# A change to a kernel

A Trainium2 kernel in Tile for eight cores. Each change is traced through the code before it is run; then its result is given, and at the end why.

## The inputs

From the reference program:

~~~python
kernel_name = 'mk_xattn_ffn_d1_seqx_r8_1ece05'
~~~

The reference program's inputs, by name, type and shape, before any split over the cores:

~~~text
x: bfloat16 [16, 256, 128]
ctx_768: bfloat16 [16, 64, 96]
L0_xattn_Wq: bfloat16 [128, 128]
L0_xattn_bq: bfloat16 [128]
L0_xattn_Wk: bfloat16 [96, 128]
L0_xattn_bk: bfloat16 [128]
L0_xattn_Wv: bfloat16 [96, 128]
L0_xattn_bv: bfloat16 [128]
L0_xattn_Wo: bfloat16 [128, 128]
L0_xattn_bo: bfloat16 [128]
L0_ffn_gate_w: bfloat16 [64, 128]
L0_ffn_gate_bias: bfloat16 [64]
L0_ffn_eg_w: bfloat16 [64, 64, 128]
L0_ffn_eu_w: bfloat16 [64, 64, 128]
L0_ffn_ed_w: bfloat16 [64, 128, 64]
L0_ffn_sg_w: bfloat16 [128, 128]
L0_ffn_su_w: bfloat16 [128, 128]
L0_ffn_sd_w: bfloat16 [128, 128]
~~~

## The kernel

This version passes the check below.

~~~python
import contextlib
import ml_dtypes
import numpy as np
import concourse.bass as bass
from concourse import mybir
from concourse.libnrt import PhysicalAddress, get_dma_mask_from_physical, logical_to_physical_core_id
BF = mybir.dt.bfloat16
F32 = mybir.dt.float32
I32 = mybir.dt.int32
ACT = mybir.ActivationFunctionType
ALU = mybir.AluOpType
AX = mybir.AxisListType
ENG = mybir.EngineType
RG = [list(range(8))]
SHARD = ("core_a", "core_b", "hbm")
SCALE = 1.0 / float(np.sqrt(8.0))
NFIX = 8
NLATE = 32 - NFIX
POOL = (0, 1, 2, 3, 4)
CACT = (5, 6, 7)
NEX = 6
LIMIT = 60.0
SAFE = "the value is a sum of one-hot products with a table of valid offsets"
def input_shard_spec():
    return {
        "x": (SHARD, None, None),
        "ctx_768": (SHARD, None, None),
        "L0_ffn_eg_w": (SHARD, None, None),
        "L0_ffn_eu_w": (SHARD, None, None),
        "L0_ffn_ed_w": (SHARD, None, None),
    }
C_SEL, C_ONE, C_M4, C_IO, C_TL, C_TU, C_EC, C_H, C_END = 0, 256, 320, 324, 388, 452, 516, 518, 534
def _consts():
    c = np.zeros((128, C_END), np.float32)
    for r in range(4):
        for hh in range(4):
            pp, s2 = divmod(hh, 2)
            o = C_SEL + pp * 128 + s2 * 64
            c[32 * r + hh, o : o + 64] = -1.0
    for p in range(128):
        s2 = p // 64
        for pp in range(2):
            o = C_ONE + pp * 32 + pp * 16 + s2 * 8
            c[p, o : o + 8] = 1.0
        c[p, C_M4 + (p % 32) // 8] = 1.0
        c[p, C_H + p // 8] = 1.0
    c[:, C_IO : C_IO + 64] = np.arange(64)[None]
    e = np.arange(64)
    c[:64, C_TL : C_TL + 64] = e[None, :] < e[:, None]
    c[:64, C_TU : C_TU + 64] = e[:, None] < e[None, :]
    c[:64, C_EC] = 128 * e
    c[:, C_EC + 1] = 1.0
    return c.astype(ml_dtypes.bfloat16)
def bc(ap, dim, n):
    shape = list(ap.shape)
    shape[dim] = n
    return ap.broadcast_to(shape)
def kernel(tc, ins, outs):
    nc = tc.nc
    out = outs[0]
    const_d = nc.inline_tensor(_consts(), name="kconst")
    ident_d = nc.inline_tensor(np.eye(128).astype(ml_dtypes.bfloat16), name="kident")
    x, ctx = ins["x"], ins["ctx_768"]
    with tc.sbuf_pool(name="sb", bufs=1) as sb:
        nc.scalar.preload_act_table_set("natural_log_exp_and_others")
        xs = sb.tile([128, 2, 2, 128], BF, name="xs")
        gu_raw = sb.tile([128, 8, 128], BF, name="gu_raw")
        d_raw = sb.tile([128, 8, 64], BF, name="d_raw")
        ctx_s = sb.tile([128, 96], BF, name="ctx_s")
        cst = sb.tile([128, C_END], BF, name="cst")
        idt = sb.tile([128, 128], BF, name="idt")
        bqf = sb.tile([128, 1], F32, name="bqf")
        wq = sb.tile([128, 128], BF, name="wq")
        wk = sb.tile([96, 128], BF, name="wk")
        wv = sb.tile([96, 128], BF, name="wv")
        wo = sb.tile([128, 128], BF, name="wo")
        bqk = sb.tile([128, 2], BF, name="bqk")
        rows = sb.tile([1, 2, 128], BF, name="rows")
        sh_raw = sb.tile([128, 3, 128], BF, name="sh_raw")
        gw_raw = sb.tile([64, 128], BF, name="gw_raw")
        gb = sb.tile([128, 64], BF, name="gb")
        gbc = sb.tile([64, 1], BF, name="gbc")
        sp = nc.sync.dma_start
        sp(out=xs[:].rearrange("p b j h -> p b (j h)"), in_=x.rearrange("b (p j) h -> p b (j h)", j=2))
        sp(out=idt[:], in_=ident_d[:, :])
        sp(out=ctx_s[:], in_=ctx.rearrange("b s c -> (b s) c"))
        sp(out=wk[:], in_=ins["L0_xattn_Wk"][:, :])
        sp(out=wq[:], in_=ins["L0_xattn_Wq"][:, :])
        sp(out=gu_raw[0:64], in_=ins["L0_ffn_eg_w"].rearrange("e i h -> i e h"))
        sp(out=gu_raw[64:128], in_=ins["L0_ffn_eu_w"].rearrange("e i h -> i e h"))
        sp(out=wv[:], in_=ins["L0_xattn_Wv"][:, :])
        sp(out=d_raw[:], in_=ins["L0_ffn_ed_w"].rearrange("e h i -> h e i"))
        sp(out=wo[:], in_=ins["L0_xattn_Wo"][:, :])
        sp(out=rows[:, 1], in_=ins["L0_xattn_bo"].rearrange("(o p) -> o p", o=1))
        sp(out=gw_raw[:], in_=ins["L0_ffn_gate_w"][:, :])
        for i, n in enumerate(("sg", "su", "sd")):
            sp(out=sh_raw[:, i], in_=ins[f"L0_ffn_{n}_w"][:, :])
        po = nc.gpsimd.dma_start
        po(out=cst[:], in_=const_d[:, :])
        po(out=bqk[:, 1:2], in_=ins["L0_xattn_bk"].rearrange("(p o) -> p o", o=1))
        po(out=bqk[:, 0:1], in_=ins["L0_xattn_bq"].rearrange("(p o) -> p o", o=1))
        po(out=rows[:, 0], in_=ins["L0_xattn_bv"].rearrange("(o p) -> o p", o=1))
        po(out=gb[:], in_=bc(ins["L0_ffn_gate_bias"].rearrange("(o e) -> o e", o=1), 0, 128))
        po(out=gbc[:], in_=ins["L0_ffn_gate_bias"].rearrange("(p o) -> p o", o=1))
        ident = idt[:]
        eps = sb.tile([128, 1], F32, name="eps")
        nc.vector.memset(eps[:], 1e-5)
        zer = sb.tile([128, 512], BF, name="zer")
        nc.vector.memset(zer[:], 0.0)
        ones1 = sb.tile([1, 128], BF, name="ones1")
        nc.vector.memset(ones1[:], 1.0)
        vbd = sb.tile([128, 2, 8, 32], BF, name="vbd")
        nc.vector.memset(vbd[:], 0.0)
        combT = sb.tile([128, 512], BF, name="combT")
        nc.vector.memset(combT[64:128], 0.0)
        ex = sb.tile([128, NFIX, 2, 64], BF, name="ex")
        nc.vector.memset(ex[64:128], 0.0)
        exl = sb.tile([128, NEX, 2, 64], BF, name="exl")
        nc.vector.memset(exl[64:128], 0.0)
        prm2 = sb.tile([128, 48], BF, name="prm2")
        nc.vector.memset(prm2[64:128], 0.0)
        biasp = sb.tile([128, 64], F32, name="biasp")
        my_gu = sb.tile([128, 1024], BF, name="my_gu")
        my_d = sb.tile([128, 1024], BF, name="my_d")
        all_gu = sb.tile([128, 8, 1024], BF, name="all_gu")
        all_d = sb.tile([128, 8, 1024], BF, name="all_d")
        w_gu = sb.tile([128, NFIX, 2, 2, 64], BF, name="w_gu")
        w_gul = sb.tile([128, NLATE, 2, 2, 64], BF, name="w_gul")
        w_d = [sb.tile([128, 128], BF, name=f"w_d{j}") for j in range(NFIX)]
        w_dl = sb.tile([128, NLATE, 128], BF, name="w_dl")
        shT = sb.tile([128, 448], BF, name="shT")
        x2h = sb.tile([128, 512], BF, name="x2h")
        res = sb.tile([128, 512], BF, name="res")
        got = [sb.tile([128, 512], BF, name=f"got{r}") for r in range(1, 8)]
        cnt_i = sb.tile([1, 2], I32, name="cnt_i")
        late_i = sb.tile([1, 48], I32, name="late_i")
        rank = sb.tile([64, 1], F32, name="rank")
        agu = all_gu[:].rearrange("p r f -> p (r f)")
        ad = all_d[:].rearrange("p r f -> p (r f)")
        def gather_gu(w, off, j, s2):
            return nc.gpsimd.tensor_copy(w[:, j, :, s2], agu[:, bass.ds(off, 128)].rearrange("p (g i) -> p g i", g=2))
        def gather_d(w, off, j, s2):
            ps = slice(64 * s2, 64 * s2 + 64)
            return nc.gpsimd.tensor_copy((w[j][ps] if isinstance(w, list) else w[ps, j]), ad[ps, bass.ds(off, 128)])
        def fetch_d(w, off, j, s2):
            ps = slice(64 * s2, 64 * s2 + 64)
            return nc.sync.dma_start(out=(w[j][ps] if isinstance(w, list) else w[ps, j]), in_=ad[ps, bass.ds(off, 128)])
        with tc.psum_pool(name="px", bufs=1) as px, tc.sbuf_pool(name="sm", bufs=1) as sm, tc.manual_schedule(engines={ENG.PE, ENG.Activation, ENG.DVE, ENG.SP, ENG.Pool}):
            def ring(shape, dt, name):
                return px.tile(shape, dt, name=name, tag="s", bufs=4)
            def one(tag, shape, dt, name):
                return px.tile(shape, dt, name=name, tag=tag, bufs=1)
            V, A, T = nc.vector, nc.scalar, nc.tensor
            x2 = px.tile([128, 4, 128], F32, name="x2")
            x2f = x2[:].rearrange("p t h -> p (t h)")
            def half(b):
                return slice(256 * b, 256 * b + 256)
            def ln_tiles(n, name):
                return [sb.tile([128, n] + sfx, F32, name=k + name) for k, sfx in (("st", [6]), ("mv", [2]), ("rs", []))]
            def rstd(rs, mv):
                A.activation(rs[:], mv[:, :, 1], ACT.Ln, bias=eps[:])
                A.activation(rs[:], rs[:], ACT.Exp, scale=-0.5)
            def warm(tag, n, cols=512):
                junk = ring([128, 512], F32, "junk") if tag == "s" else one(tag, [128, 512], F32, "junk")
                for _ in range(n):
                    T.matmul(junk[:, 0:cols], zer[:, 0:128], zer[:, 0:cols], start=True, stop=True)
            xn = sb.tile([128, 4, 128], BF, name="xn")
            xT = sb.tile([128, 512], BF, name="xT")
            qT = sb.tile([128, 512], BF, name="qT")
            kT = sb.tile([128, 2, 64], BF, name="kT")
            cT = sb.tile([96, 2, 2, 64], BF, name="cT")
            kbd = sb.tile([128, 2, 4, 64], BF, name="kbd")
            ln1 = [ln_tiles(2, f"a{b}") for b in range(2)]
            xT_ps = [None, None]
            q_ps = [None, None]
            def stats(b):
                st, mv, _ = ln1[b]
                for j in range(2):
                    V.bn_stats(st[:, j], xs[:, b, j])
                for j in range(2):
                    V.bn_aggr(mv[:, j], st[:, j])
            def norm(b, j):
                _, mv, rs = ln1[b]
                V.tensor_scalar(xn[:, 2 * b + j], xs[:, b, j], mv[:, j, 0:1], rs[:, j : j + 1], ALU.subtract, ALU.mult)
            def x_T(b):
                xT_ps[b] = ring([128, 256], BF, "xT_ps")
                for j in range(2):
                    T.transpose(xT_ps[b][:, 128 * j : 128 * j + 128], xn[:, 2 * b + j], ident)
            def q_mm(b):
                q_ps[b] = ring([128, 256], F32, "q_ps")
                T.matmul(q_ps[b][:], wq[:], xT[:, half(b)], start=True, stop=True)
            def k_bd(b):
                (G if b else V).tensor_tensor(kbd[:, b], bc(kT[:, b].unsqueeze(1), 1, 4), bc(cst[:, C_M4 : C_M4 + 4].unsqueeze(2), 2, 64), ALU.mult)
            G = nc.gpsimd
            gbf = sb.tile([64, 1], F32, name="gbf")
            r_gt = sb.tile([64, 64], F32, name="r_gt")
            r_eq = sb.tile([64, 64], F32, name="r_eq")
            prm = sb.tile([64, 64], BF, name="prm")
            ix_i = sb.tile([1, 64], I32, name="ix_i")
            rk = sb.tile([64, 1], F32, name="rk")
            stack = contextlib.ExitStack()
            G.tensor_copy(bqf[:], bqk[:, 0:1])
            cc = stack.enter_context(tc.collective(replica_groups=RG, shared_outs=[all_gu[:], all_d[:]], sems=2))
            qk_m = sb.tile([128, 3], F32, name="qk_m")
            qk_b = sb.tile([128, 1], BF, name="qk_b")
            bnd = sb.tile([1, 1], F32, name="bnd")
            bnd_i = sb.tile([1, 1], I32, name="bnd_i")
            def amax(i, ap):
                V.tensor_reduce(qk_m[:, i : i + 1], ap, AX.X, ALU.max, apply_absolute_value=True)
            warm("moe", 6)
            stats(0)
            cT_ps = one("r", [96, 128], BF, "cT_ps")
            T.transpose(cT_ps[:], ctx_s[:], ident)
            rstd(*ln1[0][:0:-1])
            A.copy(cT[:], bc(cT_ps[:].rearrange("c (b s) -> c b s", b=2).unsqueeze(2), 2, 2))
            stats(1)
            rstd(*ln1[1][:0:-1])
            T.matmul(x2f, ident, xs[:].rearrange("p b j h -> p (b j h)"), start=True, stop=True, skip_group_check=True)
            k_ps = one("c", [128, 2, 64], F32, "k_ps")
            T.matmul(k_ps[:], wk[:], cT[:, :, 0], start=True, stop=True)
            A.activation(kT[:], k_ps[:], ACT.Identity, bias=bqk[:, 1:2])
            norm(0, 0)
            norm(0, 1)
            x_T(0)
            warm("moe", 1)
            norm(1, 0)
            V.tensor_copy(xT[:, half(0)], xT_ps[0][:])
            norm(1, 1)
            q_mm(0)
            x_T(1)
            A.activation(qT[:, half(0)], q_ps[0][:], ACT.Identity, bias=bqk[:, 0:1])
            k_bd(0)
            k_bd(1)
            G.tensor_copy(gbf[:], gbc[:])
            G.tensor_scalar(r_gt[:], gb[0:64], gbf[:], None, ALU.is_gt)
            G.tensor_scalar(r_eq[:], gb[0:64], gbf[:], None, ALU.is_equal)
            amax(2, kT[:].rearrange("p b s -> p (b s)"))
            V.tensor_copy(xT[:, half(1)], xT_ps[1][:])
            tp = one("moe", [128, 8, 128], BF, "tp")
            for e in range(8):
                T.transpose(tp[:, e], gu_raw[:, e], ident)
            q_mm(1)
            amax(0, qT[:, half(0)])
            V.tensor_scalar(qT[:, half(1)], q_ps[1][:], bqf[:], None, ALU.add)
            V.tensor_copy(my_gu[:], tp[:].rearrange("p e f -> p (e f)"))
            amax(1, qT[:, half(1)])
            V.scalar_tensor_tensor(qk_b[:], qk_m[:, 0:1], qk_m[:, 1:2], qk_m[:, 2:3], ALU.max, ALU.mult)
            pT = sb.tile([128, 2, 4, 2, 256], BF, name="pT")
            def scores_T(b, r, m=None):
                rr = slice(32 * r, 32 * r + 32)
                e_ps = ring([128, 2, 256], F32, "e_ps")
                for pp in range(2):
                    T.matmul(e_ps[:, pp], kbd[rr, b, 2 * pp : 2 * pp + 2].rearrange("p h k -> p (h k)"), qT[rr, half(b)], start=True, stop=m is None, tile_position=(32 * r, 0))
                    if m is not None:
                        T.matmul(e_ps[:, pp], cst[rr, C_SEL + 128 * pp : C_SEL + 128 * pp + 128], m[rr, half(b)], start=False, stop=True, tile_position=(32 * r, 0))
                A.activation(pT[:, b, r], e_ps[:], ACT.Exp, scale=SCALE)
            for r in range(3):
                scores_T(0, r)
            warm("r", 2)
            scores_T(0, 3)
            scores_T(1, 0)
            v_ps = one("c", [128, 2, 128], F32, "v_ps")
            for b in range(2):
                T.matmul(v_ps[:, b], cT[:, b].rearrange("c u s -> c (u s)"), wv[:], start=True, stop=False)
                T.matmul(v_ps[:, b], ones1[:], rows[:, 0], start=False, stop=True)
            cc.remote_dma_broadcast_einops(all_gu[:], my_gu[:], remote_sem=cc.sems[0], repeat="R p f -> S p R f")
            G.tensor_tensor(r_eq[:], r_eq[:], cst[0:64, C_TL : C_TL + 64], ALU.mult)
            G.tensor_tensor(r_eq[:], r_eq[:], r_gt[:], ALU.add)
            G.tensor_scalar(biasp[:], gb[:], 0.5, None, ALU.add)
            scores_T(1, 1)
            bd_ps = one("r", [1, 16], F32, "bd_ps")
            T.matmul(bd_ps[:, 0:16], qk_b[:], cst[:, C_H : C_H + 16], start=True, stop=True)
            def v_bd(b):
                vv = v_ps[:, b].rearrange("k (r q d) -> k r q d", r=4, q=4)
                vb = vbd[:, b].rearrange("k p c -> k (p c)").rearrange("k (r z) -> k r z", r=4)
                for s2 in range(2):
                    ps = slice(64 * s2, 64 * s2 + 64)
                    for pp in range(2):
                        o = pp * 48 + s2 * 8
                        V.tensor_copy(vb[ps, :, o : o + 8], vv[ps, :, 2 * pp + s2])
            scores_T(1, 2)
            scores_T(1, 3)
            tp2 = one("moe", [128, 8, 128], BF, "tp2")
            for e in range(8):
                for s2 in range(2):
                    T.transpose(tp2[64 * s2 : 64 * s2 + 64, e], d_raw[:, e], ident)
            v_bd(0)
            V.tensor_reduce(bnd[:], bd_ps[:, 0:16], AX.X, ALU.max)
            V.tensor_scalar(bnd_i[:], bnd[:], LIMIT / SCALE, None, ALU.is_gt)
            v_bd(1)
            sT_ps = one("r", [128, 448], BF, "sT_ps")
            for i in range(3):
                T.transpose(sT_ps[:, 128 * i : 128 * i + 128], sh_raw[:, i], ident)
            T.transpose(sT_ps[:, 384:448], gw_raw[:], idt[0:64, 0:64])
            _, (big,) = nc.values_load_multi_w_load_instructions(bnd_i[0:1, 0:1], min_val=0, max_val=1, skip_runtime_bounds_check_because=SAFE)
            with tc.If(big > 0):
                m_sb = sb.tile([128, 4, 4, 32], BF, name="m_sb")
                mT = sb.tile([128, 512], BF, name="mT")
                V.memset(m_sb[:], 0.0)
                for b in range(2):
                    for r in range(4):
                        rr = slice(32 * r, 32 * r + 32)
                        s_ps = ring([128, 2, 256], F32, "s_ps")
                        for j in range(2):
                            t = 2 * b + j
                            T.matmul(s_ps[:, j], qT[rr, 128 * t : 128 * t + 128], kbd[rr, b].rearrange("p h k -> p (h k)"), start=True, stop=True, tile_position=(32 * r, 0))
                        V.tensor_reduce(m_sb[:, 2 * b : 2 * b + 2, r, 0:4], s_ps[:].rearrange("p j (h k) -> p j h k", h=4), AX.X, ALU.max)
                    mT_ps = ring([128, 256], BF, "mT_ps")
                    for j in range(2):
                        T.transpose(mT_ps[:, 128 * j : 128 * j + 128], m_sb[:, 2 * b + j].rearrange("p r c -> p (r c)"), ident)
                    A.copy(mT[:, half(b)], mT_ps[:])
                    for r in range(4):
                        scores_T(b, r, mT)
            at = sb.tile([128, 512], BF, name="at")
            rd = sb.tile([128, 512], F32, name="rd")
            xn2 = sb.tile([128, 4, 128], BF, name="xn2")
            ln2 = [ln_tiles(2, f"b{b}") for b in range(2)]
            hold = {}
            def attend_mm(b):
                den_ps = ring([128, 256], F32, "den_ps")
                for pp in range(2):
                    for r in range(4):
                        T.matmul(den_ps[32 * r : 32 * r + 32], cst[:, C_ONE + 32 * pp : C_ONE + 32 * pp + 32], pT[:, b, r, pp], start=(pp == 0), stop=(pp == 1), tile_position=(0, 32 * r))
                return den_ps
            def attend_v(b):
                od_ps = one("c" if b == 0 else "moe", [128, 256], F32, "od_ps")
                for pp in range(2):
                    for r in range(4):
                        T.matmul(od_ps[32 * r : 32 * r + 32], vbd[:, b, 2 * r + pp], pT[:, b, r, pp], start=(pp == 0), stop=(pp == 1), tile_position=(0, 32 * r))
                return od_ps
            def attend_ln(b, den_ps):
                A.activation(rd[:, half(b)], den_ps[:], ACT.Ln)
            def attend_rd(b):
                A.activation(rd[:, half(b)], rd[:, half(b)], ACT.Exp, scale=-1.0)
            def attend(b, od_ps):
                V.tensor_tensor(at[:, half(b)], od_ps[:], rd[:, half(b)], ALU.mult)
            def x2_add(b):
                for t in (2 * b, 2 * b + 1):
                    T.matmul(x2[:, t], at[:, 128 * t : 128 * t + 128], wo[:], start=False, stop=True, skip_group_check=True)
            def ln2_stats(b):
                st, mv, rs = ln2[b]
                for j in range(2):
                    V.bn_stats(st[:, j], x2[:, 2 * b + j])
                for j in range(2):
                    V.bn_aggr(mv[:, j], st[:, j])
                rstd(rs, mv)
            def xn2_op(b, j):
                _, mv, rs = ln2[b]
                V.tensor_scalar(xn2[:, 2 * b + j], x2[:, 2 * b + j], mv[:, j, 0:1], rs[:, j : j + 1], ALU.subtract, ALU.mult)
            with stack:
                V.tensor_reduce(rank[:], r_eq[:], AX.X, ALU.add)
                V.tensor_scalar(prm[:], cst[0:64, C_IO : C_IO + 64], rank[:], None, ALU.is_equal)
                V.tensor_copy(my_d[:], tp2[:].rearrange("p e f -> p (e f)"))
                V.tensor_scalar(rk[:], rank[:], float(2 * NFIX), None, ALU.is_ge)
                A.copy(shT[:], sT_ps[:])
                den = [attend_mm(b) for b in range(2)]
                od = [attend_v(0)]
                od.append(attend_v(1))
                ix_ps = one("r", [1, 64], F32, "ix_ps")
                T.matmul(ix_ps[:], cst[0:64, C_EC : C_EC + 1], prm[:], start=True, stop=True)
                for b in range(2):
                    attend_ln(b, den[b])
                for b in range(2):
                    attend_rd(b)
                attend(0, od[0])
                for t in range(4):
                    T.matmul(x2[:, t], ones1[:], rows[:, 1], start=False, stop=True, skip_group_check=True)
                warm("s", 1)
                x2_add(0)
                attend(1, od[1])
                V.tensor_copy(ix_i[:], ix_ps[:])
                x2_add(1)
                ln2_stats(0)
                ln2_stats(1)
                xn2_op(0, 0)
                xn2_op(0, 1)
                xn2_op(1, 0)
                A.preload_act_table_set("silu_and_others")
                warm("c", 4)
                cc.remote_dma_broadcast_einops(all_d[:], my_d[:], remote_sem=cc.sems[1], repeat="R p f -> S p R f")
                nc.gpsimd.tensor_copy(ex[0:64], bc(prm[:, 0 : 2 * NFIX].rearrange("p (j s) -> p j s", s=2).unsqueeze(3), 3, 64))
                cc.wait_inc(cc.sems[0], 16, acquire=[all_gu[:]])
                cc.wait_inc(cc.sems[1], 16, acquire=[all_d[:]])
            th = sb.tile([128, 4, 64], F32, name="th")
            sc = sb.tile([128, 4, 64], F32, name="sc")
            gm = sb.tile([128, 4, 8], F32, name="gm")
            g8 = sb.tile([128, 4, 8], F32, name="g8")
            gk = sb.tile([128, 4, 8], F32, name="gk")
            ms = sb.tile([128, 4, 64], F32, name="ms")
            t8 = sb.tile([128, 4, 8], F32, name="t8")
            ssum = sb.tile([128, 4], F32, name="ssum")
            rsum = sb.tile([128, 4], F32, name="rsum")
            sel = sb.tile([128, 4, 64], F32, name="sel")
            comb = sb.tile([128, 4, 64], BF, name="comb")
            x2T = [None, None]
            def bt(b):
                return slice(2 * b, 2 * b + 2)
            def to_h(b):
                x2T[b] = ring([128, 256], BF, "x2T_ps")
                for j in range(2):
                    T.transpose(x2T[b][:, 128 * j : 128 * j + 128], xn2[:, 2 * b + j], ident)
            def logits(b):
                V.tensor_copy(x2h[:, half(b)], x2T[b][:])
                lg = one("c" if b == 0 else "moe", [128, 2, 64], F32, "lg")
                for j in range(2):
                    t = 2 * b + j
                    T.matmul(lg[:, j], x2h[:, 128 * t : 128 * t + 128], shT[:, 384:448], start=True, stop=True)
                A.activation(th[:, bt(b)], lg[:], ACT.Tanh, scale=0.5)
            def r_sc(b):
                V.scalar_tensor_tensor(sc[:, bt(b)], th[:, bt(b)], 0.5, bc(biasp[:].unsqueeze(1), 1, 2), ALU.mult, ALU.add)
            def r_gm(b):
                V.tensor_reduce(gm[:, bt(b)], sc[:, bt(b)].rearrange("p t (g e) -> p t g e", g=8), AX.X, ALU.max)
            def r_g8(b):
                for t in (2 * b, 2 * b + 1):
                    V.max(g8[:, t], gm[:, t])
            def r_gk(b):
                V.tensor_tensor(gk[:, bt(b)], gm[:, bt(b)], bc(g8[:, bt(b), 3:4], 2, 8), ALU.is_ge)
            def r_ms(b):
                V.tensor_tensor(ms[:, bt(b)].rearrange("p t (g e) -> p (t g) e", g=8), sc[:, bt(b)].rearrange("p t (g e) -> p (t g) e", g=8), bc(gk[:, bt(b)].rearrange("p t g -> p (t g)").unsqueeze(2), 2, 8), ALU.mult)
            def r_t8(b):
                for t in (2 * b, 2 * b + 1):
                    V.max(t8[:, t], ms[:, t])
            def r_sum(b):
                V.tensor_reduce(ssum[:, bt(b)], t8[:, bt(b), 0:6], AX.X, ALU.add)
            def r_sel(b):
                for t in (2 * b, 2 * b + 1):
                    V.scalar_tensor_tensor(sel[:, t], ms[:, t], t8[:, t, 5:6], ms[:, t], ALU.is_ge, ALU.mult)
            def r_eps(b):
                V.tensor_scalar(ssum[:, bt(b)], ssum[:, bt(b)], 1e-8, None, ALU.add)
            def r_rec(b):
                V.reciprocal(rsum[:, bt(b)], ssum[:, bt(b)])
            def r_comb(b):
                for t in (2 * b, 2 * b + 1):
                    V.tensor_scalar(comb[:, t], sel[:, t], rsum[:, t : t + 1], None, ALU.mult)
            def r_combT(b):
                cbT_ps = one("moe" if b else "r", [64, 256], BF, "cbT_ps")
                for j in range(2):
                    T.transpose(cbT_ps[:, 128 * j : 128 * j + 128], comb[:, 2 * b + j], ident)
                V.tensor_copy(combT[0:64, half(b)], cbT_ps[:])
            s_sb = [sm.tile([128, 512], BF, name=f"s_sb{i}") for i in range(NFIX + 2)]
            u_sb = [sm.tile([128, 512], BF, name=f"u_sb{i}") for i in range(NFIX + 1)]
            su_sb = [sm.tile([128, 512], BF, name=f"su_sb{i}") for i in range(NFIX)]
            c_sb = [sm.tile([128, 512], BF, name=f"c_sb{i}") for i in range(3)]
            cu_sb = [sm.tile([128, 512], BF, name=f"cu_sb{i}") for i in range(4)]
            h_sb = [sm.tile([128, 512], BF, name=f"h_sb{i}") for i in range(5)]
            h_sh = sm.tile([128, 512], BF, name="h_sh")
            g_t, u_t, c_t = {}, {}, {}
            def wgu(w, j, g):
                return w[:, j, g].rearrange("p s i -> p (s i)")
            def s_of(j):
                return s_sb[NFIX if j < 0 else j][:]
            def gu_mm(j, t, g):
                t[j] = ring([128, 512], F32, "gu_ps")
                T.matmul(t[j][:], shT[:, 128 * g : 128 * g + 128] if j < 0 else wgu(w_gu, j, g), x2h[:], start=True, stop=True)
            def g_mm(j):
                gu_mm(j, g_t, 0)
            def u_mm(j):
                gu_mm(j, u_t, 1)
            def silu(j):
                A.activation(s_of(j), g_t[j][:], ACT.Silu)
            def pre(j):
                g_mm(j)
                u_mm(j)
                evac(j)
            def evac(j):
                silu(j)
                A.copy(u_sb[j if j >= 0 else NFIX][:], u_t[j][:])
                if j in POOL:
                    nc.gpsimd.tensor_tensor(su_sb[j][:], u_sb[j][:], s_of(j), ALU.mult)
            def cmb(j):
                c_t[j] = ring([128, 512], F32, "c_ps") if j in CACT else one(("c", "moe", "c", "moe", "r")[j], [128, 512], F32, "c_ps")
                T.matmul(c_t[j][:], ex[:, j].rearrange("p s f -> p (s f)"), combT[:], start=True, stop=True)
                if j in CACT:
                    A.copy(c_sb[(j + 1) % 3][:], c_t[j][:])
            def hid(j):
                V.tensor_tensor(h_sb[j % 5][:], (c_sb[(j + 1) % 3] if j in CACT else c_t[j])[:], su_sb[j][:], ALU.mult)
            def gate(j):
                V.tensor_tensor(su_sb[j][:], u_sb[j][:], s_of(j), ALU.mult)
            def down(j):
                for t in range(4):
                    h = (h_sh if j < 0 else h_sb[j % 5])[:, 128 * t : 128 * t + 128]
                    T.matmul(x2[:, t], h, shT[:, 256:384] if j < 0 else w_d[j][:], start=False, stop=True, skip_group_check=True)
            _, offs_po = nc.values_load_multi_w_load_instructions(ix_i[0:1, 0 : 2 * NFIX], engines=[ENG.Pool], min_val=0, max_val=63 * 128, skip_runtime_bounds_check_because=SAFE)
            for s in range(2 * NFIX):
                gather_gu(w_gu, offs_po[s], s // 2, s % 2)
            _, offs_sp = nc.values_load_multi_w_load_instructions(ix_i[0:1, 0 : 2 * NFIX], engines=[ENG.SP], min_val=0, max_val=63 * 128, skip_runtime_bounds_check_because=SAFE)
            for j in range(NFIX):
                fetch_d(w_d, offs_sp[2 * j], j, 0)
            for j in range(6, NFIX):
                fetch_d(w_d, offs_sp[2 * j + 1], j, 1)
            to_h(0)
            xn2_op(1, 1)
            to_h(1)
            logits(0)
            logits(1)
            r_sc(0)
            r_gm(0)
            pre(-1)
            r_g8(0)
            r_sc(1)
            r_gk(0)
            r_gm(1)
            r_ms(0)
            r_g8(1)
            pre(0)
            r_t8(0)
            r_gk(1)
            r_sum(0)
            r_ms(1)
            r_sel(0)
            r_eps(0)
            r_t8(1)
            r_rec(0)
            pre(1)
            for j in range(3):
                gather_d(w_d, offs_po[2 * j + 1], j, 1)
            pre(2)
            r_sum(1)
            r_comb(0)
            r_sel(1)
            r_eps(1)
            r_rec(1)
            pre(3)
            r_combT(0)
            r_comb(1)
            pre(4)
            for j in range(3, 6):
                gather_d(w_d, offs_po[2 * j + 1], j, 1)
            r_combT(1)
            lt = one("r", [64, 64], F32, "lt")
            act_f = sb.tile([64, 1], F32, name="act_f")
            act_b = sb.tile([64, 1], BF, name="act_b")
            pos = sb.tile([64, 1], F32, name="pos")
            for t in range(4):
                T.matmul(lt[:, 0:1], comb[:, t], cst[:, C_EC + 1 : C_EC + 2], start=(t == 0), stop=(t == 3))
            g_mm(5)
            cmb(0)
            cmb(1)
            u_mm(5)
            evac(5)
            V.scalar_tensor_tensor(act_f[:], lt[:, 0:1], 0.0, rk[:], ALU.is_gt, ALU.mult)
            V.tensor_copy(act_b[:], act_f[:])
            V.tensor_tensor(h_sh[:], u_sb[NFIX][:], s_of(-1), ALU.mult)
            lp = one("r", [64, 64], F32, "lp")
            T.matmul(lp[:, 0:1], cst[0:64, C_TU : C_TU + 64], act_b[:], start=True, stop=True)
            hid(0)
            pre(6)
            cmb(2)
            hid(1)
            V.tensor_copy(pos[:], lp[:, 0:1])
            V.tensor_scalar(prm2[0:64], cst[0:64, C_IO : C_IO + 48], pos[:], act_f[:], ALU.is_equal, ALU.mult)
            pre(7)
            cmb(3)
            hid(2)
            li = one("r", [1, 64], F32, "li")
            T.matmul(li[:, 0:48], cst[0:64, C_EC : C_EC + 1], prm2[0:64], start=True, stop=True)
            T.matmul(li[:, 48:49], act_b[:], cst[0:64, C_EC + 1 : C_EC + 2], start=True, stop=True)
            cmb(5)
            gate(5)
            V.tensor_scalar(cnt_i[:, 0:1], li[:, 48:49], 1.0, None, ALU.max)
            V.tensor_copy(late_i[:], li[:, 0:48])
            down(-1)
            cmb(6)
            cmb(4)
            A.copy(exl[0:64], bc(prm2[0:64, 0 : 2 * NEX].rearrange("p (j s) -> p j s", s=2).unsqueeze(3), 3, 64))
            down(0)
            cmb(7)
            for j in range(3, NFIX):
                if j + 1 == NFIX:
                    _, (n,) = nc.values_load_multi_w_load_instructions(cnt_i[0:1, 0:1], min_val=1, max_val=48, skip_runtime_bounds_check_because=SAFE)
                if j < NFIX - 2:
                    down(j - 2)
                hid(j)
                if j < 5:
                    gate(j + 3)
            gp, up, cp = [None] * 2, [None] * 2, [None] * 2
            for i in range(2):
                gp[i], up[i] = ring([128, 512], F32, "g_l"), ring([128, 512], F32, "u_l")
                cp[i] = one("moe" if i else "c", [128, 512], F32, "c_l")
            sl = s_sb[NFIX:] + s_sb[:2]
            s_w, s_wd, s_pe, s_pc, s_a, s_cu, s_h, s_x2, s_done, s_hp = (tc.alloc_semaphore(n) for n in ("s_w", "s_wd", "s_pe", "s_pc", "s_a", "s_cu", "s_h", "s_x2", "s_done", "s_hp"))
            s_d = [tc.alloc_semaphore(f"s_d{i}") for i in range(8)]
            fin = [t[:] for t in (w_dl, w_gul, *w_d[4:], x2h, combT, all_gu, all_d, prm2, exl, x2, res, *h_sb, late_i, *gp, *up, *cp, *sl, *c_sb[:2], *cu_sb)]
            with tc.tile_critical(name="late", done={(s_done, 1): fin}):
                regs = {}
                def late_down(k, ts=range(4), sem=None, count=None):
                    nc.tensor.wait_ge(s_wd, k + 1)
                    nc.tensor.wait_ge(s_d[k % 8], 16 * (k // 8 + 1))
                    nc.tensor.wait_ge(sem or s_h, count or k + 1)
                    for t in ts:
                        m = nc.tensor.matmul(x2[:, t], h_sb[(NFIX + k) % 5][:, 128 * t : 128 * t + 128], w_dl[:, k], start=False, stop=True, skip_group_check=True)
                    return m
                def item_down(k):
                    late_down(k) if k >= 0 else down(NFIX + k)
                def late_h(k, parts=1, eng=nc.vector, sem=s_h):
                    eng.wait_ge(s_a, 2 * k + 2)
                    for i in range(parts):
                        eng.wait_ge(s_cu, k + 1 + (i if eng is nc.vector else 0))
                        cols = slice(512 // parts * i, 512 // parts * (i + 1))
                        eng.tensor_tensor(h_sb[(NFIX + k) % 5][:, cols], sl[k % 4][:, cols], cu_sb[k % 4][:, cols], ALU.mult).then_inc(sem, 1)
                def late_c(k):
                    c = cp[k % 2]
                    if k >= 2:
                        nc.tensor.wait_ge(s_a, 2 * k - 3)
                    if k < NEX:
                        m = nc.tensor.matmul(c[:], exl[:, k].rearrange("p s f -> p (s f)"), combT[:], start=True, stop=True)
                    else:
                        for s2 in range(2):
                            m = nc.tensor.matmul(c[64 * s2 : 64 * s2 + 64], bc(prm2[:, 2 * k + s2 : 2 * k + s2 + 1], 1, 64), combT[:], start=True, stop=True, tile_position=(0, 64 * s2))
                    m.then_inc(s_pc, 1)
                def late_pair(k):
                    b = k % 2
                    if k % 8 == 0:
                        for eng in (ENG.Pool, ENG.SP):
                            _, v = nc.values_load_multi_w_load_instructions(late_i[0:1, 2 * k : 2 * k + 16], engines=[eng], min_val=0, max_val=63 * 128, skip_runtime_bounds_check_because=SAFE)
                            regs.update({(eng, 2 * k + i): v[i] for i in range(16)})
                    if k % 2 == 0:
                        for i in (k, k + 1):
                            gather_gu(w_gul, regs[ENG.Pool, 2 * i], i, 0)
                            gather_gu(w_gul, regs[ENG.Pool, 2 * i + 1], i, 1).then_inc(s_w, 1)
                        nc.gpsimd.wait_ge(s_w, k + 2)
                        for i in (k, k + 1):
                            gather_d(w_dl, regs[ENG.Pool, 2 * i + 1], i, 1).then_inc(s_wd, 1)
                        nc.gpsimd.wait_ge(s_wd, k + 2)
                    if k >= 8:
                        nc.sync.wait_ge(s_pe, 2 * (k - 4) + 1)
                    fetch_d(w_dl, regs[ENG.SP, 2 * k], k, 0).then_inc(s_d[k % 8], 16)
                    if k == 0:
                        late_c(0)
                    nc.tensor.wait_ge(s_w, k + 1)
                    if k >= 2:
                        nc.tensor.wait_ge(s_a, 2 * k - 2)
                    nc.tensor.matmul(gp[b][:], wgu(w_gul, k, 0), x2h[:], start=True, stop=True).then_inc(s_pe, 1)
                    if k >= 2:
                        nc.tensor.wait_ge(s_cu, k - 1)
                    nc.tensor.matmul(up[b][:], wgu(w_gul, k, 1), x2h[:], start=True, stop=True).then_inc(s_pe, 1)
                    if k + 1 < NLATE:
                        late_c(k + 1)
                    item_down(k - 4)
                    nc.scalar.wait_ge(s_pc, k + 1)
                    if k >= 2:
                        nc.scalar.wait_ge(s_cu, k - 1)
                    nc.scalar.copy(c_sb[b][:], cp[b][:]).then_inc(s_a, 1)
                    nc.scalar.wait_ge(s_pe, 2 * k + 1)
                    if k >= 4:
                        nc.scalar.wait_ge(s_h, k - 3)
                    nc.scalar.activation(sl[k % 4][:], gp[b][:], ACT.Silu).then_inc(s_a, 1)
                def late_cu(k, parts=1):
                    nc.vector.wait_ge(s_a, 2 * k + 1)
                    nc.vector.wait_ge(s_pe, 2 * k + 2)
                    if k >= 4:
                        nc.vector.wait_ge(s_h, k - 3)
                    for i in range(parts):
                        cols = slice(512 // parts * i, 512 // parts * (i + 1))
                        nc.vector.tensor_tensor(cu_sb[k % 4][:, cols], up[k % 2][:, cols], c_sb[k % 2][:, cols], ALU.mult).then_inc(s_cu, 1)
                def last_down(k):
                    late_cu(k, 2)
                    if k:
                        late_h(k - 1, 2, eng=nc.gpsimd, sem=s_hp)
                    late_h(k, 2)
                    for i in (3, 2):
                        item_down(k - i)
                    if not k:
                        item_down(-1)
                    for i in range(2):
                        if k:
                            late_down(k - 1, (2 * i, 2 * i + 1), s_hp, i + 1)
                        m = late_down(k, (2 * i, 2 * i + 1), count=max(k, 1) + i)
                    m.then_inc(s_x2, 1)
                    nc.vector.wait_ge(s_x2, 1)
                    nc.vector.tensor_copy(res[:], x2f).then_inc(s_done, 1)
                def late(k):
                    late_pair(k)
                    if k + 1 == NLATE:
                        return last_down(k)
                    with nc.If(n <= 2 * (k + 1)):
                        last_down(k)
                    with nc.Else():
                        late_cu(k)
                        if k:
                            late_h(k - 1)
                        late(k + 1)
                    for eng in (nc.gpsimd, nc.tensor, nc.scalar, nc.vector, nc.sync):
                        eng.nop(nofuse=True)
                late(0)
            with tc.collective(replica_groups=RG, shared_outs=[t[:] for t in got], sems=7) as cc:
                for arm in tc.SwitchCoreId([ENG.Pool, ENG.SP, ENG.Activation]):
                    rank0 = arm.logical - arm.logical % 8
                    r = arm.logical - rank0
                    def mask(a, b):
                        return get_dma_mask_from_physical(*(logical_to_physical_core_id(rank0 + k, arm.node_id_4) for k in (a, b)))
                    if r:
                        pa = PhysicalAddress.from_phys(logical_to_physical_core_id(rank0, arm.node_id_4), node_id=arm.node_id_4)
                        cc.remote_dma(got[r - 1][:], res[:], remote_sem=cc.sems[r - 1], pid=pa.pnc, routing_id=pa.rid, dma_engine_mask=mask(r, 0))
                    else:
                        cc.wait_entry_barrier(synchronizes=[got[0][:]])
                        for k, eng in zip((0, 1, 4, 5, 2, 3, 6, 7), (nc.sync, nc.sync, nc.scalar, nc.scalar, nc.sync, nc.scalar, nc.sync, nc.scalar)):
                            if k:
                                cc.wait_inc(cc.sems[k - 1], mask(k, 0).bit_count(), acquire=[got[k - 1][:]])
                            eng.dma_start(
                                out=out[2 * k : 2 * k + 2].rearrange("b (p j) h -> p b (j h)", j=2),
                                in_=(got[k - 1] if k else res)[:].rearrange("p (b f) -> p b f", b=2))
~~~

## The check

Each version is built for the chip and then run in the instruction-level simulator with its race detector on. The run must end, and the outputs must be finite and agree with the reference within bounds. A version can fail by a data race, a semaphore race, a deadlock, NaN or inf, wrong values, a read of memory that it has not written, or a refusal by the build. The simulator fills memory that was never written with NaN and refuses most reads of bytes that still belong to an earlier tile. Tile gives a tile its slot at its first write; tiles of one tag take their slots in the order in which the code first writes them, while other ready work may be reordered; a deadlock over slots is found when the kernel is built. The race detector takes semaphore waits and drains, with what follows from them, as order. Queue order serves between TensorE's matmuls and transposes, except in the row-tile case below; on another engine it does not order a compute instruction's write after an earlier compute instruction's read, whatever the distance. It also counts as data races, when nothing orders them, two engines on one PSUM bank and 32-partition quadrant, reads included; two matmuls from different row tiles of one tiling mode into one bank and quadrant; and two Pool instructions in which different Q7 cores both read or both write the same 16 partitions, the cores being counted from each operand's start partition. A wait on an engine's compute instruction covers its earlier compute instructions. Most reads of SBUF or PSUM bytes last written under another tensor's name are refused, padding included.

## Change 1, to the kernel above

~~~diff
--- before.py
+++ after.py
@@ -151,8 +151,9 @@
             def one(tag, shape, dt, name):
                 return px.tile(shape, dt, name=name, tag=tag, bufs=1)
             V, A, T = nc.vector, nc.scalar, nc.tensor
-            x2 = px.tile([128, 4, 128], F32, name="x2")
-            x2f = x2[:].rearrange("p t h -> p (t h)")
+            x2s = [px.tile([128, 512], F32, name=f"x2_{i}") for i in range(2)]
+            def x2(t):
+                return x2s[t // 2][:, t % 2 * 128 : t % 2 * 128 + 128]
             def half(b):
                 return slice(256 * b, 256 * b + 256)
             def ln_tiles(n, name):
@@ -209,13 +210,14 @@
                 V.tensor_reduce(qk_m[:, i : i + 1], ap, AX.X, ALU.max, apply_absolute_value=True)
             warm("moe", 6)
             stats(0)
-            cT_ps = one("r", [96, 128], BF, "cT_ps")
+            cT_ps = one("moe", [96, 128], BF, "cT_ps")
             T.transpose(cT_ps[:], ctx_s[:], ident)
             rstd(*ln1[0][:0:-1])
             A.copy(cT[:], bc(cT_ps[:].rearrange("c (b s) -> c b s", b=2).unsqueeze(2), 2, 2))
             stats(1)
             rstd(*ln1[1][:0:-1])
-            T.matmul(x2f, ident, xs[:].rearrange("p b j h -> p (b j h)"), start=True, stop=True, skip_group_check=True)
+            for i in range(2):
+                T.matmul(x2s[i][:, 0:256], ident, xs[:].rearrange("p b j h -> p (b j h)")[:, half(i)], start=True, stop=True, skip_group_check=True)
             k_ps = one("c", [128, 2, 64], F32, "k_ps")
             T.matmul(k_ps[:], wk[:], cT[:, :, 0], start=True, stop=True)
             A.activation(kT[:], k_ps[:], ACT.Identity, bias=bqk[:, 1:2])
@@ -256,7 +258,7 @@
                 A.activation(pT[:, b, r], e_ps[:], ACT.Exp, scale=SCALE)
             for r in range(3):
                 scores_T(0, r)
-            warm("r", 2)
+            warm("moe", 2)
             scores_T(0, 3)
             scores_T(1, 0)
             v_ps = one("c", [128, 2, 128], F32, "v_ps")
@@ -268,8 +270,8 @@
             G.tensor_tensor(r_eq[:], r_eq[:], r_gt[:], ALU.add)
             G.tensor_scalar(biasp[:], gb[:], 0.5, None, ALU.add)
             scores_T(1, 1)
-            bd_ps = one("r", [1, 16], F32, "bd_ps")
-            T.matmul(bd_ps[:, 0:16], qk_b[:], cst[:, C_H : C_H + 16], start=True, stop=True)
+            bd_ps = x2s[1][0:1, 256:272]
+            T.matmul(bd_ps, qk_b[:], cst[:, C_H : C_H + 16], start=True, stop=True, skip_group_check=True)
             def v_bd(b):
                 vv = v_ps[:, b].rearrange("k (r q d) -> k r q d", r=4, q=4)
                 vb = vbd[:, b].rearrange("k p c -> k (p c)").rearrange("k (r z) -> k r z", r=4)
@@ -285,10 +287,10 @@
                 for s2 in range(2):
                     T.transpose(tp2[64 * s2 : 64 * s2 + 64, e], d_raw[:, e], ident)
             v_bd(0)
-            V.tensor_reduce(bnd[:], bd_ps[:, 0:16], AX.X, ALU.max)
+            V.tensor_reduce(bnd[:], bd_ps, AX.X, ALU.max)
             V.tensor_scalar(bnd_i[:], bnd[:], LIMIT / SCALE, None, ALU.is_gt)
             v_bd(1)
-            sT_ps = one("r", [128, 448], BF, "sT_ps")
+            sT_ps = x2s[0][:, 256:480].bitcast(BF)
             for i in range(3):
                 T.transpose(sT_ps[:, 128 * i : 128 * i + 128], sh_raw[:, i], ident)
             T.transpose(sT_ps[:, 384:448], gw_raw[:], idt[0:64, 0:64])
@@ -336,39 +338,39 @@
                 V.tensor_tensor(at[:, half(b)], od_ps[:], rd[:, half(b)], ALU.mult)
             def x2_add(b):
                 for t in (2 * b, 2 * b + 1):
-                    T.matmul(x2[:, t], at[:, 128 * t : 128 * t + 128], wo[:], start=False, stop=True, skip_group_check=True)
+                    T.matmul(x2(t), at[:, 128 * t : 128 * t + 128], wo[:], start=False, stop=True, skip_group_check=True)
             def ln2_stats(b):
                 st, mv, rs = ln2[b]
                 for j in range(2):
-                    V.bn_stats(st[:, j], x2[:, 2 * b + j])
+                    V.bn_stats(st[:, j], x2(2 * b + j))
                 for j in range(2):
                     V.bn_aggr(mv[:, j], st[:, j])
                 rstd(rs, mv)
             def xn2_op(b, j):
                 _, mv, rs = ln2[b]
-                V.tensor_scalar(xn2[:, 2 * b + j], x2[:, 2 * b + j], mv[:, j, 0:1], rs[:, j : j + 1], ALU.subtract, ALU.mult)
+                V.tensor_scalar(xn2[:, 2 * b + j], x2(2 * b + j), mv[:, j, 0:1], rs[:, j : j + 1], ALU.subtract, ALU.mult)
             with stack:
                 V.tensor_reduce(rank[:], r_eq[:], AX.X, ALU.add)
                 V.tensor_scalar(prm[:], cst[0:64, C_IO : C_IO + 64], rank[:], None, ALU.is_equal)
                 V.tensor_copy(my_d[:], tp2[:].rearrange("p e f -> p (e f)"))
                 V.tensor_scalar(rk[:], rank[:], float(2 * NFIX), None, ALU.is_ge)
-                A.copy(shT[:], sT_ps[:])
+                A.copy(shT[:], sT_ps)
                 den = [attend_mm(b) for b in range(2)]
                 od = [attend_v(0)]
                 od.append(attend_v(1))
-                ix_ps = one("r", [1, 64], F32, "ix_ps")
-                T.matmul(ix_ps[:], cst[0:64, C_EC : C_EC + 1], prm[:], start=True, stop=True)
+                ix_ps = x2s[1][0:1, 256:320]
+                T.matmul(ix_ps, cst[0:64, C_EC : C_EC + 1], prm[:], start=True, stop=True, skip_group_check=True)
                 for b in range(2):
                     attend_ln(b, den[b])
                 for b in range(2):
                     attend_rd(b)
                 attend(0, od[0])
                 for t in range(4):
-                    T.matmul(x2[:, t], ones1[:], rows[:, 1], start=False, stop=True, skip_group_check=True)
+                    T.matmul(x2(t), ones1[:], rows[:, 1], start=False, stop=True, skip_group_check=True)
                 warm("s", 1)
                 x2_add(0)
                 attend(1, od[1])
-                V.tensor_copy(ix_i[:], ix_ps[:])
+                V.tensor_copy(ix_i[:], ix_ps)
                 x2_add(1)
                 ln2_stats(0)
                 ln2_stats(1)
@@ -433,7 +435,7 @@
                 for t in (2 * b, 2 * b + 1):
                     V.tensor_scalar(comb[:, t], sel[:, t], rsum[:, t : t + 1], None, ALU.mult)
             def r_combT(b):
-                cbT_ps = one("moe" if b else "r", [64, 256], BF, "cbT_ps")
+                cbT_ps = one("moe" if b else "c", [64, 256], BF, "cbT_ps")
                 for j in range(2):
                     T.transpose(cbT_ps[:, 128 * j : 128 * j + 128], comb[:, 2 * b + j], ident)
                 V.tensor_copy(combT[0:64, half(b)], cbT_ps[:])
@@ -468,7 +470,7 @@
                 if j in POOL:
                     nc.gpsimd.tensor_tensor(su_sb[j][:], u_sb[j][:], s_of(j), ALU.mult)
             def cmb(j):
-                c_t[j] = ring([128, 512], F32, "c_ps") if j in CACT else one(("c", "moe", "c", "moe", "r")[j], [128, 512], F32, "c_ps")
+                c_t[j] = ring([128, 512], F32, "c_ps") if j in CACT else one(("c", "moe", "c", "moe", "c")[j], [128, 512], F32, "c_ps")
                 T.matmul(c_t[j][:], ex[:, j].rearrange("p s f -> p (s f)"), combT[:], start=True, stop=True)
                 if j in CACT:
                     A.copy(c_sb[(j + 1) % 3][:], c_t[j][:])
@@ -479,7 +481,7 @@
             def down(j):
                 for t in range(4):
                     h = (h_sh if j < 0 else h_sb[j % 5])[:, 128 * t : 128 * t + 128]
-                    T.matmul(x2[:, t], h, shT[:, 256:384] if j < 0 else w_d[j][:], start=False, stop=True, skip_group_check=True)
+                    T.matmul(x2(t), h, shT[:, 256:384] if j < 0 else w_d[j][:], start=False, stop=True, skip_group_check=True)
             _, offs_po = nc.values_load_multi_w_load_instructions(ix_i[0:1, 0 : 2 * NFIX], engines=[ENG.Pool], min_val=0, max_val=63 * 128, skip_runtime_bounds_check_because=SAFE)
             for s in range(2 * NFIX):
                 gather_gu(w_gu, offs_po[s], s // 2, s % 2)
@@ -527,7 +529,7 @@
             for j in range(3, 6):
                 gather_d(w_d, offs_po[2 * j + 1], j, 1)
             r_combT(1)
-            lt = one("r", [64, 64], F32, "lt")
+            lt = one("moe", [64, 64], F32, "lt")
             act_f = sb.tile([64, 1], F32, name="act_f")
             act_b = sb.tile([64, 1], BF, name="act_b")
             pos = sb.tile([64, 1], F32, name="pos")
@@ -541,7 +543,7 @@
             V.scalar_tensor_tensor(act_f[:], lt[:, 0:1], 0.0, rk[:], ALU.is_gt, ALU.mult)
             V.tensor_copy(act_b[:], act_f[:])
             V.tensor_tensor(h_sh[:], u_sb[NFIX][:], s_of(-1), ALU.mult)
-            lp = one("r", [64, 64], F32, "lp")
+            lp = one("c", [64, 64], F32, "lp")
             T.matmul(lp[:, 0:1], cst[0:64, C_TU : C_TU + 64], act_b[:], start=True, stop=True)
             hid(0)
             pre(6)
@@ -552,7 +554,7 @@
             pre(7)
             cmb(3)
             hid(2)
-            li = one("r", [1, 64], F32, "li")
+            li = one("moe", [1, 64], F32, "li")
             T.matmul(li[:, 0:48], cst[0:64, C_EC : C_EC + 1], prm2[0:64], start=True, stop=True)
             T.matmul(li[:, 48:49], act_b[:], cst[0:64, C_EC + 1 : C_EC + 2], start=True, stop=True)
             cmb(5)
@@ -580,15 +582,15 @@
             sl = s_sb[NFIX:] + s_sb[:2]
             s_w, s_wd, s_pe, s_pc, s_a, s_cu, s_h, s_x2, s_done, s_hp = (tc.alloc_semaphore(n) for n in ("s_w", "s_wd", "s_pe", "s_pc", "s_a", "s_cu", "s_h", "s_x2", "s_done", "s_hp"))
             s_d = [tc.alloc_semaphore(f"s_d{i}") for i in range(8)]
-            fin = [t[:] for t in (w_dl, w_gul, *w_d[4:], x2h, combT, all_gu, all_d, prm2, exl, x2, res, *h_sb, late_i, *gp, *up, *cp, *sl, *c_sb[:2], *cu_sb)]
-            with tc.tile_critical(name="late", done={(s_done, 1): fin}):
+            fin = [t[:] for t in (w_dl, w_gul, *w_d[4:], x2h, combT, all_gu, all_d, prm2, exl, *x2s, res, *h_sb, late_i, *gp, *up, *cp, *sl, *c_sb[:2], *cu_sb)]
+            with tc.tile_critical(name="late", done={(s_done, 2): fin}):
                 regs = {}
                 def late_down(k, ts=range(4), sem=None, count=None):
                     nc.tensor.wait_ge(s_wd, k + 1)
                     nc.tensor.wait_ge(s_d[k % 8], 16 * (k // 8 + 1))
                     nc.tensor.wait_ge(sem or s_h, count or k + 1)
                     for t in ts:
-                        m = nc.tensor.matmul(x2[:, t], h_sb[(NFIX + k) % 5][:, 128 * t : 128 * t + 128], w_dl[:, k], start=False, stop=True, skip_group_check=True)
+                        m = nc.tensor.matmul(x2(t), h_sb[(NFIX + k) % 5][:, 128 * t : 128 * t + 128], w_dl[:, k], start=False, stop=True, skip_group_check=True)
                     return m
                 def item_down(k):
                     late_down(k) if k >= 0 else down(NFIX + k)
@@ -665,10 +667,11 @@
                     for i in range(2):
                         if k:
                             late_down(k - 1, (2 * i, 2 * i + 1), s_hp, i + 1)
-                        m = late_down(k, (2 * i, 2 * i + 1), count=max(k, 1) + i)
-                    m.then_inc(s_x2, 1)
+                        late_down(k, (2 * i, 2 * i + 1), count=max(k, 1) + i).then_inc(s_x2, 1)
                     nc.vector.wait_ge(s_x2, 1)
-                    nc.vector.tensor_copy(res[:], x2f).then_inc(s_done, 1)
+                    nc.vector.tensor_copy(res[:, half(0)], x2s[0][:, 0:256]).then_inc(s_done, 1)
+                    nc.scalar.wait_ge(s_x2, 2)
+                    nc.scalar.copy(res[:, half(1)], x2s[1][:, 0:256]).then_inc(s_done, 1)
                 def late(k):
                     late_pair(k)
                     if k + 1 == NLATE:
~~~

### Trace

1. The diff, in order.
 - `x2` (one PSUM tile) becomes `x2s[0]` and `x2s[1]`, [128,512] F32 each, with `x2(t)` taking 128 of the columns 0:256 of bank t//2.
 - `cT_ps` moves from tag "r" to "moe".
 - The identity matmul of `xs` splits into two, one per bank, columns 0:256.
 - `warm("r", 2)` becomes `warm("moe", 2)`.
 - `bd_ps` becomes `x2s[1][0:1, 256:272]`; `sT_ps` becomes `x2s[0][:, 256:480]` as BF; `ix_ps` becomes `x2s[1][0:1, 256:320]`.
 - `cbT_ps` for b=0 moves from "r" to "c", `cmb(4)` from "r" to "c", `lt` from "r" to "moe", `lp` from "r" to "c", `li` from "r" to "moe".
 - `fin` takes `*x2s`, and the done value becomes 2.
 - `last_down` increments `s_x2` twice, and `res` is copied half by DVE and half by ACT.

2. PSUM space. Before: `x2` 1, "s" 4, "moe" 1, "r" 1, "c" 1, total 8 banks. After: `x2s` 2, "s" 4, "moe" 1, "c" 1, total 8. `x2s[i]` is 512 × 4 = 2048 bytes, one bank. It fits.

3. Operands. `x2s[0][:, 256:480]` is 224 fp32, which as BF is 448 columns, matching slices 0:384 and 384:448. Each transpose writes runs of even length on a 4-byte boundary, so every element lands at its own address. ACT may read and write as `A.copy(shT[:], sT_ps)` asks. Legal.

4. The tail. `s_x2` gets one increment after t=0,1 and another after t=2,3, both from PE. DVE waits for 1 and reads only bank 0 of `x2s`; ACT waits for 2 and reads bank 1. For k=0 `item_down(-1)` precedes both; for k≥1 `late_down(k-1, ...)` precedes `late_down(k, ...)` with the same pair of t. PE matmuls complete in program order, so an increment covers the earlier ones. While DVE reads `x2s[0]`, PE writes only `x2s[1]`. `s_done` reaches 2 only when both copies have completed, and the critical section's done value is 2. No race here.

5. Written bits in the shared banks. Does a second group in the same bank disturb the residual? The first matmul into `x2s[i]` has `start=True`, stores x in columns 0:256 and sets the bits. Later comes `T.matmul(bd_ps, qk_b[:], ..., start=True, ...)` into bank `x2s[1]`, partition 0. The Trainium skill's PSUM page says that a `first_mm` matmul clears the bits over the whole 2 KiB bank on each quadrant it writes, so the bits of columns 0:256 on partitions 0–31 go clear, with the data left in place. `ix_ps` does the same again. The `sT_ps` transposes into `x2s[0]` clear too: the same page has a 2-byte transpose clearing the bank's bits as `first_mm` does, whatever its flag, on all quadrants it writes.

6. Consequence of step 5. The next write is `T.matmul(x2(t), ones1[:], rows[:, 1], start=False, ...)`. Where the bit is clear it overwrites: x is replaced by the bias in tiles 2 and 3 on partitions 0–31, and in tiles 0 and 1 on the quadrants that the transposes cleared. The residual x is lost there. That gives finite wrong values, if the kernel gets as far as a run.

7. Slots, tag "moe" early on. Order of first writes: junk, `cT_ps`, `warm("moe", 1)`, `tp`, `warm("moe", 2)`, `tp2`, `od_ps` for b=1, `lg` for b=1, `cbT_ps` for b=1, `lt`, `cmb(1)`, `cmb(3)`, `li`. `cT_ps` is read by `A.copy(cT[:], ...)` behind only `rstd(*ln1[0][:0:-1])` on ACT, which needs `stats(0)` on DVE. `tp` is read by the `my_gu` copy on DVE, which the `warm("moe", 2)` on PE waits for; the copy stands behind `q_ps[1]`, whose matmul is earlier on PE. These all proceed.

8. Slots, tag "c". `cbT_ps` b=0 follows `lg` b=0, whose reader is the Tanh. `cmb(0)` follows the `combT` copy. `lp` follows `cmb(0)`, whose reader `hid(0)` is written after `lp`: does PE wait on something behind itself? DVE order is `act_f`, `act_b`, `h_sh`, `hid(0)`; `hid(0)` needs `c_t[0]`, `su_sb[0]` and no part of `lp`, so it runs and frees "c". `cmb(2)` then waits for the `pos` copy, which stands behind `hid(0)` and `hid(1)`; `hid(1)` needs `cmb(1)`, already issued. `cmb(4)` waits for `hid(2)`, which needs `cmb(2)`. No cycle.

9. Slots, tag "moe", `lt` and `cmb(1)`. `cmb(1)` waits for the reader of `lt`, the `act_f` op on DVE. That op needs only the four `lt` matmuls and `rk`, and precedes `hid(1)`. It closes.

10. Slots, tag "moe", `li`. The lines run `cmb(3)`, `hid(2)`, `li = one("moe", ...)`. `cmb(3)` picks `("c", "moe", "c", "moe", "c")[3]`, which is "moe", with `bufs=1`. The only reader of `c_t[3]` is `hid(3)`: 3 is not in `CACT`, so it reads the PSUM tile itself. `hid(3)` is written in `for j in range(3, NFIX):`, after `li`. So the first `li` matmul on PE must wait for `hid(3)` on DVE.

11. What stands ahead of `hid(3)` on DVE? The order is `hid(2)`, `gate(5)`, `V.tensor_scalar(cnt_i[:, 0:1], li[:, 48:49], ...)`, `V.tensor_copy(late_i[:], li[:, 0:48])`, then `hid(3)`. `cnt_i` and `late_i` read `li`. `tc.manual_schedule` names `ENG.DVE` and `ENG.PE`, so the written order holds on both. The ring closes: `li` needs the slot, the slot needs `hid(3)`, `hid(3)` stands behind `cnt_i`, and `cnt_i` needs `li`. Under the old tag "r" `li` followed only `lp`, whose reader `pos` came earlier on DVE.

12. Weighing. Two faults remain: the cleared written bits (steps 5 and 6), certain in a run, and the slot cycle (steps 10 and 11), fixed by the written order and found while the kernel is built, before any value exists. The cycle is met first. Forecast: a deadlock over the single "moe" slot, with wrong values the fault that would follow if the order on DVE were not held.

Verdict before the run: it deadlocks (chance of passing: 2 in 100).

### Result

The version deadlocked.

~~~text
concourse.bass_interp.DeadlockException: Deadlock detected!
Tile li_841 (needed by I-842, InstMatmult from kernel.py::558) is waiting for a slot of tag 'moe' of pool 'px' (bufs=1); all of that tag's slots are held by c_ps_838.
If the tiles on a line above must be live at the same time, raise bufs= for their tag or give some of them another tag.
Core 0, ins I-843, InstMatmult from kernel.py::559 deadlocked waiting for instruction I-842, InstMatmult from kernel.py::558 to start in instruction I-843
Core 0, ins I-845, InstMatmult from kernel.py::474 deadlocked waiting for instruction I-843, InstMatmult from kernel.py::559 to start in instruction I-845
Core 0, ins I-846, InstTensorCopy from kernel.py::476 deadlocked waiting for instruction I-845, InstMatmult from kernel.py::474 to complete in instruction I-846
Core 0, ins I-848, InstTensorScalarPtr from kernel.py::562 deadlocked waiting for instruction I-842, InstMatmult from kernel.py::558 to complete in instruction I-848
Core 0, ins I-848, InstTensorScalarPtr from kernel.py::562 deadlocked waiting for instruction I-843, InstMatmult from kernel.py::559 to complete in instruction I-848
Core 0, ins I-849, InstTensorCopy from kernel.py::563 deadlocked waiting for instruction I-842, InstMatmult from kernel.py::558 to complete in instruction I-849
Core 0, ins I-849, InstTensorCopy from kernel.py::563 deadlocked waiting for instruction I-848, InstTensorScalarPtr from kernel.py::562 to start in instruction I-849
Core 0, ins I-850, InstMatmult from kernel.py::484 deadlocked waiting for instruction I-845, InstMatmult from kernel.py::474 to start in instruction I-850
Core 0, ins I-851, InstMatmult from kernel.py::484 deadlocked waiting for instruction I-850, InstMatmult from kernel.py::484 to start in instruction I-851
Core 0, ins I-852, InstMatmult from kernel.py::484 deadlocked waiting for instruction I-851, InstMatmult from 
~~~

## Trying a fix

Steps 10 and 11 found it: `li_841` (I-842) waits for `c_ps_838`, `cmb(3)`'s tile, while I-848 is `cnt_i`, ahead of `hid(3)`. `li` needs a slot freed by `hid(2)`: "c". Steps 5 and 6 also hold, so the `xs` matmuls must follow all scratch writes into `x2s`.

~~~diff
--- before.py
+++ after.py
@@ -217,6 +217,4 @@
             stats(1)
             rstd(*ln1[1][:0:-1])
-            for i in range(2):
-                T.matmul(x2s[i][:, 0:256], ident, xs[:].rearrange("p b j h -> p (b j h)")[:, half(i)], start=True, stop=True, skip_group_check=True)
             k_ps = one("c", [128, 2, 64], F32, "k_ps")
             T.matmul(k_ps[:], wk[:], cT[:, :, 0], start=True, stop=True)
@@ -361,4 +359,6 @@
                 ix_ps = x2s[1][0:1, 256:320]
                 T.matmul(ix_ps, cst[0:64, C_EC : C_EC + 1], prm[:], start=True, stop=True, skip_group_check=True)
+                for i in range(2):
+                    T.matmul(x2s[i][:, 0:256], ident, xs[:].rearrange("p b j h -> p (b j h)")[:, half(i)], start=True, stop=True, skip_group_check=True)
                 for b in range(2):
                     attend_ln(b, den[b])
@@ -555,5 +555,5 @@
             cmb(3)
             hid(2)
-            li = one("moe", [1, 64], F32, "li")
+            li = one("c", [1, 64], F32, "li")
             T.matmul(li[:, 0:48], cst[0:64, C_EC : C_EC + 1], prm2[0:64], start=True, stop=True)
             T.matmul(li[:, 48:49], act_b[:], cst[0:64, C_EC + 1 : C_EC + 2], start=True, stop=True)
~~~

`li` follows `cmb(2)`, freed by `hid(2)` ahead of `cnt_i`; `cmb(4)` then waits only for `late_i`, which needs nothing behind it on PE. The moved matmuls set the residual's bits last and leave the scratch data in place. Banks stay at 8. They now wait for the `shT` and `bnd` reads, both free to run. The risk is a fault in the tail or in bank sharing that the deadlock hid. Chance of passing: 84 in 100.

The patched version passed the check.

The run confirms that the patched version ends with right values, though not on a chip; neither the new tag of `li` nor the move of the `xs` matmuls was tested alone, so the need to move the `xs` matmuls is not proven by it. The patch cures the fault and gives up their early issue. "must follow all scratch writes" is too strong: the `sT_ps` transposes force it, but `bd_ps` and `ix_ps` could use `start=False` on columns whose bits are clear, disjoint from the residual's and from each other's (as printed, 256:272 and 256:320 overlap).

## Why change 1 failed

The rule that decides the case is that a tag with `bufs=1` hands its slot on only after the last reader of the tile that holds it. It comes from the code and the message. Before the change `li` had tag "r", whose previous tile `lp` is read by the `pos` copy, earlier on DVE.

The second fault has its rule in the Trainium skill's PSUM page: `first_mm`, or a 2-byte transpose, clears the bits of the whole bank in the quadrants written.

On a chip. The build stops while the instructions are being ordered, so no program exists and nothing reaches a chip.

The trace in hindsight. The forecast was right, by the true cause: steps 10 and 11 decided it.

The words "earlier on PE" in step 7 hold against `warm("moe", 2)`, the instruction that waits for the `my_gu` copy: `q_mm(1)` is written after the eight `tp` transposes and before that warm-up, so no cycle follows there.

The cleared written bits of steps 5 and 6 never showed in a run, because the deadlock came first. The patched version lacks that fault: both x matmuls follow the `sT_ps` transposes and the `bd_ps` and `ix_ps` matmuls, so no later write clears the bits before the residual is added to.

To carry over. When a tile moves to another single-slot tag under a fixed engine order, find the last reader of that tag's previous tile and check that it waits, through its engine's order or through its data, for nothing that itself waits for the first write of the new tile. Here `hid(3)` stood behind a reader of the new tile on its own engine.
